# A change to a kernel

A Trainium2 kernel in raw Bass for eight cores. Each change is traced through the code before it is run; then its result is given, and at the end why.

## The inputs

The reference program's inputs, by name, type and shape, before any split over the cores:

~~~text
x: float32 [16, 64, 512]
ctx_4096: float32 [16, 64, 512]
mask_1x1xSxS2_bk0: bool [1, 1, 64, 64]
L0_ffn_weight: float32 [512, 512]
L0_ffn_bias: float32 [512]
L0_ffn_centroids: float32 [64, 512]
L0_ffn_assignments: int32 [512]
L1_xattn_Wq: float32 [512, 4096]
L1_xattn_Wk: float32 [512, 1024]
L1_xattn_Wv: float32 [512, 1024]
L1_xattn_Wo: float32 [4096, 512]
L1_xattn_q_norm_w: float32 [128]
L1_xattn_k_norm_w: float32 [128]
L1_ffn_W: float32 [512, 512]
L1_ffn_b: float32 [512]
L1_ffn_A: float32 [64, 512]
L1_ffn_B: float32 [512, 64]
L1_ffn_gate_w: float32 [4, 512]
L1_ffn_gate_b: float32 [4]
L2_xattn_Wq: float32 [512, 4096]
L2_xattn_Wk: float32 [512, 1024]
L2_xattn_Wv: float32 [512, 1024]
L2_xattn_Wo: float32 [4096, 512]
L2_ffn_W_gate: float32 [1376, 512]
L2_ffn_W_up: float32 [1376, 512]
L2_ffn_W_down: float32 [512, 1376]
L3_ffn_gate_w: int32 [512, 1792]
L3_ffn_gate_z: int32 [4, 1792]
L3_ffn_gate_s: float32 [4, 1792]
L3_ffn_up_w: int32 [512, 1792]
L3_ffn_up_z: int32 [4, 1792]
L3_ffn_up_s: float32 [4, 1792]
L3_ffn_down_w: int32 [1792, 512]
L3_ffn_down_z: int32 [14, 512]
L3_ffn_down_s: float32 [14, 512]
~~~

## The kernel

This version passes the check below. Parts that the changes do not touch are left out, as marked.

~~~python
from contextlib import ExitStack
import numpy as np
import concourse.bass as bass
from concourse import mybir
F32 = mybir.dt.float32
F32R = mybir.dt.float32r
BF16 = mybir.dt.bfloat16
I32 = mybir.dt.int32
U8 = mybir.dt.uint8
ALU = mybir.AluOpType
ACT = mybir.ActivationFunctionType
AX = mybir.AxisListType
P = 128
CORES = 8
B, C, N = 16, 64, 512
D = N
KT = D // P
T = B * C
NT = T // P
BATCHES = P // C
NC = 64
HG, HD, GROUPS = 4, 128, 8
FF = 1376
FQ = 1792
QT = FQ // P
UP = 32
RANKS = (0, 8, 16, 32, 64)
MR, RG = RANKS[-1], RANKS[-1] + 4
# ... lines 29 to 45 stand in the diff
        nothing = lambda eng, *more: None
        self.scalar = self.vector = self.gpsimd = self.tensor = self.vector_last = nothing
        self.sync = nothing
        self.beside = lambda eng, g: None
        self.steps_scalar = self.steps_vector = self.steps_tensor = self.steps_gpsimd = lambda eng, *more: {}
        self.scalar_early = self.vector_early = nothing
class Order:
    def __init__(self, eng, sem):
        self.eng, self.sem, self.count = eng, sem, 0
    def link(self, ins):
        ins.then_inc(self.sem, 1)
        self.count += 1
        self.eng.wait_ge(self.sem, self.count)
def run(schedule, parts):
    for step, i in schedule:
        if step in parts:
            parts[step](i)
# ... lines 63 to 67 left out
    for _ in range(3):
# ... lines 69 to 74 left out
def row_statistics(m, ve, order, x):
    order.link(ve.bn_stats(m.stats[:, :], x))
    order.link(ve.bn_aggr(m.mean_var[:, :], m.stats[:, :]))
    order.link(ve.tensor_scalar(m.var[:, :], m.mean_var[:, 1:2], EPS_LN, None, ALU.add))
def row_scales(m, ve, order):
    rsqrt(ve, order, m.rstd[:, :], m.var[:, :], m.bits[:, 0:1], m.half[:, 0:1], m.tmp[:, 0:1])
def scaled_rows(m, ve, dst, x):
    return ve.tensor_scalar(dst, x, m.mean_var[:, 0:1], m.rstd[:, 0:1], ALU.subtract, ALU.mult)
def normalise(m, ve, order, dst, x):
    row_statistics(m, ve, order, x)
    row_scales(m, ve, order)
    return scaled_rows(m, ve, dst, x)
def centre(m, ve, order, dst, x):
    row_statistics(m, ve, order, x)
    return ve.tensor_scalar(dst, x, m.mean_var[:, 0:1], None, ALU.subtract)
def normed(layer):
# ... lines 91 to 169 stand in the diff
        self.scope = ctx
# ... lines 171 to 177 stand in the diff
        self.bits = self.sb("rsqrt_bits", [P, 8], I32)
        self.half, self.tmp = self.sb("rsqrt_half", [P, 8]), self.sb("rsqrt_tmp", [P, 8])
        self.ones_row, self.ones_col = self.sb("ones_row", [1, P]), self.sb("ones_col", [P, 1])
        self.ps = [ctx.enter_context(nc.psum_tensor(f"bank{i}", [P, 512], F32)) for i in range(8)]
# ... lines 182 to 188 stand in the diff
        self.stream = Stream(self)
        self.qn, self.kn = self.sb("q_rows", [P, HG, HD]), self.sb("k_rows", [P, 2, HD])
        self.qT, self.kT = self.sb("qT", [P, BATCHES, HG, C]), self.sb("kT", [P, 2, P])
        self.v = self.sb("v_rows", [P, 2, 2, HD])
        self.prob, self.pT = self.sb("probs", [P, 4, P]), self.sb("probsT", [P, 512])
        self.o = self.sb("heads", [P, HG, BATCHES, C])
        self.group_sems = {h: self.sem(f"group_{h}") for h in (
            "q", "kv", "projected", "v_copied", "q_ready", "k_ready", "q_turned", "k_turned", "qT_copied", "kT_copied",
            "scores", "exp", "rtotal", "probs_gpsimd", "probs_vector", "probs_turned", "probT_copied", "heads", "heads_copied")}
    def sb(self, name, shape, dt=F32):
        return self.scope.enter_context(self.nc.sbuf_tensor(f"sb_{name}", shape, dt))
    def sem(self, name):
        return self.ctx.enter_context(self.nc.semaphore(name))
def turn_tokens(m, pe, layer, bank):
    pe.wait_ge(m.s_xn, normed(layer))
    for k in range(KT):
        last = pe.transpose(m.ps[bank][:, k * P:(k + 1) * P], m.xn[:, k * P:(k + 1) * P], m.ident[:, :])
# ... lines 206 to 216 stand in the diff
def context_and_clusters(m, beside):
    ph = Phase()
    SCALE, THRESHOLD, SHARPNESS = 1.0 / 8.0, 0.01, 10.0
    STEPS = BATCHES * KT
    BUFFERS = 2 * BATCHES
# ... lines 222 to 229 stand in the diff
    prob = [m.qn.rearrange("p h d -> p (h d)"), m.qT.rearrange("p b h r -> p (b h r)"), m.xn]
    pT = [m.prob, m.pT.rearrange("p (k n) -> p k n", k=KT)]
    nb = m.sb("l0_nbias", [P, 3])
    tot, rt = m.sb("l0_total", [P, 2, STEPS]), m.sb("l0_rtotal", [P, STEPS])
# ... lines 234 to 236 left out
    bias = m.sb("c0_bias", [1, D])
    dmx, dtot = m.sb("c0_max", [P, 1]), m.sb("c0_total", [P, 1])
    hits, qsel = m.sb("c0_hits", [P, NC]), m.sb("c0_row_hit", [P, 1])
    owner, ownerf = m.sb("c0_owner", [NC, D], I32), m.sb("c0_owner_f", [NC, D])
    mine, minef = m.sb("c0_partition", [NC, 1], I32), m.sb("c0_partition_f", [NC, 1])
    onehot, need = m.sb("c0_onehot", [NC, D]), m.sb("c0_needed", [NC, 1])
# ... lines 243 to 247 left out
    dense_sb = m.sb("c0_dense", [P, D])
    s_rows = [m.sem(f"l0_rows_loaded_{u}") for u in range(2)]
    s_batch = [m.sem(f"l0_batch_loaded_{u}") for u in range(BUFFERS)]
    s_high, s_low = m.sem("l0_high_parts"), m.sem("l0_low_parts")
    s_iota = m.sem("c0_iota")
    s_xn, s_score, s_nb, s_exp = m.sem("l0_xn"), m.sem("l0_scores"), m.sem("l0_nbias"), m.sem("l0_exp")
    s_turn, s_pT, s_val = m.sem("l0_probT"), [m.sem(f"l0_probT_copied_{u}") for u in range(2)], m.sem("l0_out")
    s_onorm, s_oT = m.sem("l0_out_normed"), m.sem("l0_out_turned")
    s_xn2, s_x2t, s_x2T = m.sem("c0_xn"), m.sem("c0_xn_turned"), m.sem("c0_xT")
    s_dot, s_shift, s_cexp, s_hits = m.sem("c0_dots"), m.sem("c0_shifted"), m.sem("c0_exp"), m.sem("c0_hits")
    s_cnt, s_miss, s_nmiss, s_flag = m.sem("c0_count"), m.sem("c0_missing_ready"), m.sem("c0_missing_sum"), m.sem("c0_flag")
    s_densec = m.sem("c0_dense_copied")
    s_dense, s_chitb, s_col, s_qsel = m.sem("c0_dense"), m.sem("c0_hit_wide"), m.sem("c0_column"), m.sem("c0_row_hit")
# ... lines 261 to 267 stand in the diff
        eng.dma_start(x2[u][:, :], m.d["x2"][n]).then_inc(s_batch[u], 16)
        eng.dma_start(c2[u][:, :], m.d["ctx2"][n]).then_inc(s_batch[u], 16)
    def load_rows(eng, j):
        u = j % 2
        eng.dma_start(ctxT[u][:, :, :], m.d["ctxT"][j].rearrange("p (k t) -> p k t", k=KT)).then_inc(s_rows[u], 16)
        eng.dma_start(x_rows[u][:, :], m.d["x"][j * P:(j + 1) * P, :]).then_inc(s_rows[u], 16)
    def sync(sp):
        load_batch(sp, 0)
        sp.dma_start(m.ident[:, :], m.d["ident"]).then_inc(m.s_ident, 16)
        for n in range(1, BUFFERS):
            load_batch(sp, n)
        load_rows(sp, 0)
        load_rows(sp, 1)
        sp.dma_start(m.ctxT_own[:, :, :], m.d["ctxT"][0].rearrange("p (k t) -> p k t", k=KT)).then_inc(m.s_const, 16)
        sp.dma_start(cen[:, :, :], m.d["c0_centroids"].rearrange("p (k c) -> p k c", k=KT)).then_inc(m.s_const, 16)
        sp.dma_start(bias[:, :], m.d["c0_bias"]).then_inc(m.s_const, 16)
        sp.dma_start(owner[:, :], m.d["c0_owner"].to_broadcast([NC, D])).then_inc(m.s_const, 16)
    ph.sync = sync
# ... lines 286 to 296 left out
    first = [("norm", (0, 1)), ("split", 0), ("norm", (1, BUFFERS)), ("split", 1)]
# ... lines 298 to 303 left out
    def further(eng, parts, j):
        eng.wait_ge(s_flag, j - 1)
# ... lines 306 to 310 left out
    def gpsimd(pool):
        def split(n):
            u, w = n % 2, n % BUFFERS
            pool.wait_ge(s_high, 2 * n + 1)
            pool.tensor_tensor(cs[u][second_half, :], c2[w][second_half, :], cs[u][second_half, :].bitcast(F32), ALU.subtract).then_inc(s_low, 1)
            pool.wait_ge(s_low, 2 * n + 1)
            pool.wait_ge(s_high, 2 * n + 2)
            pool.tensor_tensor(xs[1][u][:, :], x2[w][:, :], xs[0][u][:, :].bitcast(F32), ALU.subtract).then_inc(s_low, 1)
            pool.wait_ge(s_low, 2 * n + 2)
        parts = dict(split=split)
        run(first, parts)
        pool.iota(mine[:, :], [[0, 1]], base=0, channel_multiplier=1).then_inc(s_iota, 1)
        further(pool, parts, 2)
    ph.gpsimd = gpsimd
    def scalar(act):
# ... lines 326 to 329 left out
        def split(n):
# ... lines 331 to 344 left out
        def turn(s):
            if s % 2 == 0:
                act.wait_ge(s_turn, s + 1)
                if s >= 2:
                    act.wait_ge(s_val, s - 1)
                act.activation(pT[0][:, :, :], pT_ps[0][:, :].rearrange("p (k n) -> p k n", k=KT), ACT.Copy).then_inc(s_pT[0], 1)
# ... lines 351 to 364 left out
        parts = dict(load=load, split=split, scores=scores, turn=turn, xturn=xturn, dots=dots, dense=dense)
# ... lines 366 to 368 left out
    ph.scalar = scalar
    def vector(ve, after):
        order = Order(ve, s_order)
# ... lines 372 to 391 left out
        def split(n):
# ... lines 393 to 398 left out
        def turn(s):
            if s % 2 == 1:
                ve.wait_ge(s_turn, s + 1)
                if s >= 2:
                    ve.wait_ge(s_val, s - 1)
                ve.tensor_copy(pT[1][:, :, :], pT_ps[1][:, :].rearrange("p (k n) -> p k n", k=KT)).then_inc(s_pT[1], 1)
# ... lines 405 to 449 left out
        parts = dict(norm=norm, split=split, scores=scores, turn=turn, onorm=onorm, oturn=oturn, scales=scales, rows=rows, dots=dots,
# ... lines 451 to 460 left out
    ph.vector = vector
    def tensor(pe):
# ... lines 463 to 473 left out
        def turn(s):
            pe.wait_ge(s_exp, s + 1)
            if s == 0:
                pe.wait_ge(m.s_ident, 16)
            if s >= 2:
                pe.wait_ge(s_pT[s % 2], s // 2)
            for k in range(KT):
                last = pe.transpose(pT_ps[s % 2][:, k * P:(k + 1) * P], prob[s % SB][:, k * P:(k + 1) * P], m.ident[:, :])
            last.then_inc(s_turn, 1)
        def values(s):
            j, b, r = s // STEPS, s % STEPS // KT, s % KT
            if s % STEPS == 0:
                pe.wait_ge(s_rows[j % 2], 32 * (j // 2 + 1))
                if j:
                    pe.wait_ge(s_onorm, j)
            pe.wait_ge(s_pT[s % 2], s // 2 + 1)
            for k in range(KT):
                last = pe.matmul(o_ps[:, r * P + b * C:r * P + (b + 1) * C], pT[s % 2][:, k, :],
                                 ctxT[j % 2][:, k, b * C:(b + 1) * C], start=(k == 0), stop=(k == KT - 1))
            last.then_inc(s_val, 1)
# ... lines 494 to 525 left out
        parts = dict(scores=scores, turn=turn, values=values, oturn=oturn, xturn=xturn, dots=dots, dense=dense, count=count, check=check)
# ... lines 527 to 532 left out
    ph.tensor = tensor
    return ph
def attention(m, rotary, n, layer, beside):
    ph = Phase()
    G = GROUPS
    KV = 2 * HD
    KEYS = C if rotary else P
# ... lines 540 to 544 left out
    _, kv_ps, qT_ps, kT_ps, s_ps, pT_ps, o_ps, y_ps = m.ps
    q_ps = [y_ps if g == 1 else m.ps[0] for g in range(G)]
    S = lambda h: m.sem(f"{n}_{h}")
# ... lines 548 to 563 left out
    else:
# ... lines 565 to 569 left out
        s_kvT = S("kvT_ready")
    w_d = m.d[f"{n}_w"]
    queries = lambda g: [("q_first", g), ("q", g)]
    schedule = [("kv", 0), *queries(0), ("use_q", 0)] if rotary else [*queries(0), ("use_q", 0), ("kv", 0)]
    schedule += [*queries(1), ("turn_q", 0), ("turn_k", 0), ("use_q", 1), ("scores", 0), ("kv", 1), ("turn_p", 0), ("heads", 0)]
    for g in range(1, G):
        schedule += [("turn_q", g), ("turn_k", g)]
        schedule += [("q_first", g + 1)] if g + 1 < G else []
        schedule += [("scores", g)]
        schedule += [("q", g + 1), ("use_q", g + 1), ("kv", g + 1)] if g + 1 < G else [("project", g - 1)]
        schedule += [("keys_turn", 0)] if g + 1 == G else []
        schedule += [("turn_p", g)]
        schedule += [("keys_exp", 0)] if g + 2 == G else []
# ... lines 583 to 589 stand in the diff
    def stream():
        for step, g in schedule:
            first, last = {"q_first": (0, None), "q": (PIECE, s_q), "kv": (2 * PIECE, s_kv), "project": (3 * PIECE, s_wo)}.get(step, (0, None))
# ... lines 593 to 599 stand in the diff
        if rotary:
            sp.dma_start(cosk[:, :], m.d["cosk"]).then_inc(s_tab, 16)
            sp.dma_start(sink[:, :], m.d["sink"]).then_inc(s_tab, 16)
            for b in range(BATCHES):
                sp.dma_start(mask_in[b * C:(b + 1) * C, :], m.d["mask"]).then_inc(s_tab, 16)
        else:
            sp.dma_start(nw[:, :], m.d[f"{n}_norm_w"]).then_inc(s_tab, 16)
    ph.sync = sync
    def scalar_first(act):
        act.wait_ge(m.s_const, 64)
        for b in range(BATCHES):
            act.activation(kvT[:, :, b, 0, :], m.ctxT_own[:, :, b * C:(b + 1) * C], ACT.Copy).then_inc(s_kvT, 1)
    ph.scalar_first = scalar_first
    def over_total(eng, j):
        return eng.tensor_tensor(prob[:, j, :], prob[:, j, :], rt[:, j].unsqueeze(2).broadcast_to([P, 2, KEYS]), ALU.mult)
    def gpsimd(pool):
        def use_q(g):
            if rotary:
                pool.wait_ge(s_rot, g + 1)
                if g:
                    pool.wait_ge(s_qt, base + g)
                pool.tensor_tensor(qn[:, :, :], qa[:, :, :], qb[:, :, :], ALU.add).then_inc(s_qn, 1)
        def scores(g):
            pool.wait_ge(s_rt, base + g + 1)
            over_total(pool, slice(2, 4)).then_inc(s_pn, 1)
            beside.beside(pool, g)
        run(ph.schedule, dict(use_q=use_q, scores=scores, **beside.steps_gpsimd(pool)))
    ph.gpsimd = gpsimd
    def scalar(act):
        if not rotary:
            act.wait_ge(m.s_xT, turned(layer))
            for b in range(BATCHES):
                act.activation(kvT[:, :, b, 1, :], m.xT[:, :, b * C:(b + 1) * C], ACT.Copy).then_inc(s_kvT, 1)
        def use_q(g):
            if not rotary:
# ... lines 635 to 637 left out
                act.activation(sq[:, 0:HG, :], q_ps[g][:, :].rearrange("p (h d) -> p h d", h=HG), ACT.Square).then_inc(s_sq, 1)
        def kv(g):
# ... lines 640 to 642 left out
            else:
                src = kv_ps[:, :].rearrange("p (b w) -> p b w", b=2)
# ... lines 645 to 672 left out
        def turn_p(g):
            cols = 4 * KEYS
# ... lines 675 to 678 left out
        run(ph.schedule, dict(use_q=use_q, kv=kv, turn_q=turn_q, turn_k=turn_k, scores=scores, turn_p=turn_p, **beside.steps_scalar(act)))
        keep_turned(m, act, layer + 1, 0)
    ph.scalar = scalar
# ... lines 682 to 690 left out
    ph.vector_early = vector_early
    def vector(ve, order):
# ... lines 693 to 701 left out
        low, high = slice(0, half), slice(half, HD)
        def use_q(g):
            if rotary:
                src = q_ps[g][:, :].rearrange("p (h d) -> p h d", h=HG)
# ... lines 706 to 735 left out
        def scores(g):
# ... lines 737 to 739 left out
            if rotary:
                ve.wait_ge(s_th, g + 1)
                ve.tensor_tensor(prob[:, :, :], prob[:, :, :], mask[:, :].unsqueeze(1).broadcast_to([P, 4, KEYS]), ALU.add).then_inc(s_mk, 1)
# ... lines 743 to 751 left out
            over_total(ve, slice(0, 2)).then_inc(s_pv, 1)
        def heads(g):
# ... lines 754 to 756 left out
            src = o_ps[:, :].rearrange("p (b h r) -> p b h r", b=BATCHES, h=HG)
            ve.tensor_copy(o[:, :, :, :].rearrange("p h b r -> p b h r"), src).then_inc(s_oc, 1)
        run(ph.schedule, dict(use_q=use_q, kv=kv, scores=scores, heads=heads, **beside.steps_vector(ve, order)))
        ve.wait_ge(s_wo, base + G)
        order.link(ve.tensor_tensor(m.x_own[:, :], m.x_own[:, :], y_ps[:, :], ALU.add))
        (centre if rotary else normalise)(m, ve, order, m.xn[:, :], m.x_own[:, :]).then_inc(m.s_xn, 1)
        beside.vector_last(ve, order)
# ... lines 764 to 773 stand in the diff
            elif g > 1:
                pe.wait_ge(s_rot if rotary else s_qn, (0 if rotary else base) + g)
            queries_of(g, (0, 1)).then_inc(m.s_half, 1)
        def q(g):
            queries_of(g, (2, 3)).then_inc(s_q, 1)
        def kv(g):
# ... lines 780 to 787 left out
            for b in range(1 if rotary else BATCHES):
                for k in range(KT):
                    rows = m.ctxT_own[:, k, :] if rotary else kvT[:, k, b, :, :].rearrange("p s r -> p (s r)")
# ... lines 791 to 809 left out
        def scores(g):
# ... lines 811 to 814 left out
            for b in range(BATCHES):
                for hp in range(2):
                    at = hp * 2 + b if rotary else b * 2 + hp
# ... lines 818 to 820 left out
        def turn_p(g):
# ... lines 822 to 825 left out
            for j in range(2 if rotary else 4):
                src = prob[:, 2 * j:2 * j + 2, :].rearrange("p b k -> p (b k)") if rotary else prob[:, j, :]
# ... lines 828 to 843 left out
        def project(g):
            pe.wait_ge(s_oc, base + g + 1)
            for h in range(HG):
                if h % 2 == 0:
                    w = m.stream.plain(pe, f"{n}_wo{g}_{h // 2}")
                c = slice(h % 2 * D, (h % 2 + 1) * D)
                last = pe.matmul(y_ps[:, :], o[:, h, :, :].rearrange("p b r -> p (b r)"), w[:, c],
                                 start=(g == 0 and h == 0), stop=(g == G - 1 and h == HG - 1))
                if h == 1:
                    last.then_inc(m.s_half, 1)
            last.then_inc(s_wo, 1)
        run(ph.schedule[1:] if rotary else ph.schedule, dict(q_first=q_first, q=q, kv=kv, turn_q=turn_q, turn_k=turn_k, scores=scores, turn_p=turn_p, heads=heads, project=project, **beside.steps_tensor(pe)))
        turn_tokens(m, pe, layer + 1, 0)
    ph.tensor = tensor
    return ph
def ranked_linear(m, after):
    ph = Phase()
    ag, bb, gb = m.sb("r1_a_gate", [P, KT, RG]), m.sb("r1_b", [MR + 1, D]), m.sb("r1_gate_b", [P, 4])
# ... lines 862 to 864 left out
    hg_ps, y_ps, rT_ps = m.ps[1], m.ps[2], m.ps[3]
    S = lambda h: m.sem(f"r1_{h}")
    s_small, s_init, s_hg, s_nb, s_ex, s_rk, s_rT, s_rc, s_y, s_w = (S(h) for h in (
# ... lines 868 to 874 stand in the diff
        sp.dma_start(bb[:, :], m.d["r1_b"]).then_inc(s_small, 16)
        sp.dma_start(gb[:, :], m.d["r1_gate_b"].to_broadcast([P, 4])).then_inc(s_small, 16)
    ph.sync = sync
    def scalar(act):
# ... lines 879 to 881 left out
        act.activation(rT[0:MR, :], rT_ps[0:MR, 0:P], ACT.Copy).then_inc(s_rc, 1)
        keep_turned(m, act, 4, 5)
    ph.scalar = scalar
    def vector(ve, order):
# ... lines 886 to 905 left out
        ve.wait_ge(s_y, 1)
        order.link(ve.tensor_tensor(m.x_own[:, :], m.x_own[:, :], y_ps[:, :], ALU.add))
        centre(m, ve, order, m.xn[:, :], m.x_own[:, :]).then_inc(m.s_xn, 1)
    ph.vector = vector
    def tensor(pe):
        pe.wait_ge(m.s_xT, turned(3))
# ... lines 912 to 919 left out
        last.then_inc(s_w, 1)
# ... lines 921 to 924 left out
        pe.matmul(y_ps[:, :], rT[:, :], bb[:, :], start=False, stop=True).then_inc(s_y, 1)
        after.tensor(pe, early=True)
        turn_tokens(m, pe, 4, 5)
    ph.tensor = tensor
    return ph
def gated_feedforward(m, beside):
    ph = Phase()
    chunks = [(c, min(512, FF - c)) for c in range(0, FF, 512)]
    blocks = [(i, min(P, FF - i)) for i in range(0, FF, P)]
# ... lines 934 to 944 stand in the diff
        return [f"f2_{step}{c}_{h}" for h in range(2 if step in ("gate", "up") else len(pairs(c)))] if step != "turn" else []
    def stream():
        for step, c in schedule:
            names = pieces(step, c)
            for h, name in enumerate(names):
                ends = {"gate": s_g, "up": s_u, "down": s_y}[step]
                used = (ends, c + 1) if h + 1 == len(names) else next_half(m)
                if step == "down":
# ... lines 953 to 976 stand in the diff
            w = chunks[c][1]
            act.wait_ge(s_g, c + 1)
            if c >= 2:
                act.wait_ge(s_hid, c - 1)
            if c == 0:
                act.wait_ge(s_scales, 1)
# ... lines 983 to 995 stand in the diff
            at, w = chunks[c]
# ... lines 997 to 1049 stand in the diff
    ph = Phase()
    ek, ekT = m.sb("n3_k_exp", [P, D]), m.sb("n3_kT", [P, KT, P])
    HEADS = P // 8
    kvm = m.sb("n3_kv_heads", [P, P + HEADS])
    blocks, eq = m.sb("n3_blocks", [P, P]), m.v.rearrange("p a b d -> p (a b d)")
# ... lines 1055 to 1061 stand in the diff
    def load(sp):
        sp.dma_start(blocks[:, :], m.d["blocks"]).then_inc(s_in, 16)
        sp.dma_start(ctx[:, :], m.d["ctx"]).then_inc(s_in, 16)
    ph.load = load
    def steps_scalar(act):
        def keys_exp(_):
            act.wait_ge(s_nb, 1)
            act.activation(ek[:, :], ctx[:, :], ACT.Exp, bias=nb[:, 0:1], accum_out=tot[:, :]).then_inc(s_ek, 1)
        def keys_turn(_):
            act.wait_ge(s_kt, 1)
            act.activation(ekT[:, :, :], kT_ps[:, :].rearrange("p (k c) -> p k c", k=KT), ACT.Copy).then_inc(s_kT, 1)
        return dict(keys_exp=keys_exp, keys_turn=keys_turn)
    ph.steps_scalar = steps_scalar
    def steps_vector(ve, order):
        def keys(_):
            ve.wait_ge(s_in, 32)
            order.link(ve.tensor_reduce(mx[:, :], ctx[:, :], AX.X, ALU.max))
            ve.tensor_scalar(nb[:, :], mx[:, :], -1.0, None, ALU.mult).then_inc(s_nb, 1)
        return dict(keys=keys)
    ph.steps_vector = steps_vector
    def vector_masked(ve, order):
# ... lines 1083 to 1085 left out
        ve.tensor_copy(kvm[:, P:P + HEADS], blocks[:, :].rearrange("p (h e) -> p h e", h=HEADS)[:, :, 0]).then_inc(s_kvm, 1)
        ve.scalar_tensor_tensor(kvm[:, 0:P], kv_ps[:, 0:P], rt[:, 0:1], blocks[:, :], ALU.mult, ALU.mult).then_inc(s_kvm, 1)
    ph.vector_masked = vector_masked
    def steps_tensor(pe):
# ... lines 1090 to 1094 left out
        def keys_values(_):
# ... lines 1096 to 1099 left out
        return dict(keys_turn=keys_turn, keys_values=keys_values)
    ph.steps_tensor = steps_tensor
# ... lines 1102 to 1104 left out
    ph.scalar = scalar
    def vector(ve, order):
        beside.vector_early(ve)
        for h in range(2):
            ks = slice(2 * h, 2 * h + 2)
            src = yT_ps[h][:, 0:2 * (P + HEADS)].rearrange("p (k n) -> p k n", k=2)
# ... lines 1111 to 1119 left out
    ph.vector = vector
# ... lines 1121 to 1134 left out
    ph.tensor = tensor
    return ph
def quantised_feedforward(m):
    ph = Phase()
# ... lines 1139 to 1141 left out
    xT, rem, out_acc = m.xT, m.qn, m.prob
    xp = [m.sb(f"f3_x_part_{i}", [P, KT, P], BF16) for i in range(PARTS)]
    in_group = m.sb("f3_in_group", [P, QT, UP + KT])
    xs, hs = m.sb("f3_x_sums", [UP + KT, 2, P]), m.sb("f3_hidden_sums", [QT, P])
# ... lines 1146 to 1151 left out
    LAG = 4
    sil = m.sb("f3_silu", [P, 2, P])
    hid, hrem = (m.sb(f"f3_{h}", [P, DEEP, P]) for h in ("hidden", "hidden_rest"))
    hp = [m.sb(f"f3_hidden_part_{i}", [P, DEEP, P], BF16) for i in range(PARTS)]
    scaled = [a.rearrange("p b h r -> p (b h) r").rearrange("p (g x) r -> p g (x r)", g=KT) for a in (m.qT,)] + [m.pT[:, :].rearrange("p (g t) -> p g t", g=KT)]
    g_ps, u_ps, corr_ps, d_ps = m.ps[0:2], m.ps[2:4], m.ps[4], m.ps[5:7]
    misc_ps = m.ps[7]
    S = lambda h: m.sem(f"f3_{h}")
    s_w = [S(f"w_loaded_{i}") for i in range((QT + 3) // 4)]
    s_small, s_sz = S("small_loaded"), S("scale_zero_ready")
    s_parts, s_rem, s_xs, s_xsc = S("x_parts"), S("x_rest"), S("x_sums"), S("x_sums_copied")
    s_g, s_u, s_acc, s_sil, s_hid, s_hp0, s_hp1, s_hp2, s_hrem = (S(h) for h in (
# ... lines 1164 to 1167 left out
    s_d, s_dacc, s_hs, s_hsc, s_y = (S(h) for h in ("down", "down_scaled", "hidden_sums", "hidden_sums_copied", "y"))
# ... lines 1169 to 1171 left out
    ph.clear = clear
# ... lines 1173 to 1175 left out
        for dst, src in ((sgu[:, :, :, :], m.d["f3_scales"].rearrange("p (j t g) -> p j t g", j=2, t=QT)),
                         (sd[:, :, :], m.d["f3_down_scales"].rearrange("p (k g) -> p k g", k=KT)),
                         (sz[gate_rows, :], m.d["f3_gate_scale_rows"]), (sz_z[gate_rows, :], m.d["f3_gate_zero_rows"]),
                         (sz[up_rows, :], m.d["f3_up_scale_rows"]), (sz_z[up_rows, :], m.d["f3_up_zero_rows"]),
                         (in_group[:, :, :], m.d["f3_in_group"].rearrange("p (t g) -> p t g", t=QT)),
                         (szd[:, :], m.d["f3_down_scale_rows"]), (szd_z[:, :], m.d["f3_down_zero_rows"])):
            sp.dma_start(dst, src).then_inc(s_small, 16)
    ph.load = load
    def load_weights(pool, i):
        pool.dma_start(w[:, 2 * i:2 * i + 2, :], m.d["f3_w"][2 * i:2 * i + 2].rearrange("t p n -> p t n")).then_inc(s_w[i // 2], 16)
    ph.load_weights = load_weights
    schedule = []
    schedule = [("zero", 0)]
# ... lines 1189 to 1194 left out
    def gpsimd(pool):
        def gate_up(t):
            u = t % 2
            pool.wait_ge(s_us, t + 1)
            pool.tensor_tensor(scaled[u][:, 0:2, :], scaled[u][:, 0:2, :], scaled[u][:, 2:4, :], ALU.add).then_inc(s_add, 1)
            pool.wait_ge(s_add, 3 * t + 1)
            pool.tensor_tensor(scaled[u][:, 0, :], scaled[u][:, 0, :], scaled[u][:, 1, :], ALU.add).then_inc(s_add, 1)
            pool.wait_ge(s_add, 3 * t + 2)
            pool.tensor_tensor(acc[:, u, 1, :], acc[:, u, 1, :], scaled[u][:, 0, :], ALU.add).then_inc(s_add, 1)
        def hidden(t):
            w = t % DEEP
            pool.wait_ge(s_hp0, t + 1)
            pool.tensor_tensor(hrem[:, w, :], hid[:, w, :], hp[0][:, w, :], ALU.subtract).then_inc(s_hrem, 1)
        def last_parts(t):
            w = t % DEEP
            pool.wait_ge(s_hp1, t + 1)
            pool.tensor_tensor(hp[2][:, w, :], hrem[:, w, :], hp[1][:, w, :], ALU.subtract).then_inc(s_hp2, 1)
        run(schedule, dict(gate_up=gate_up, hidden=hidden, last_parts=last_parts))
    ph.gpsimd = gpsimd
    def scalar(act):
        act.wait_ge(m.s_turned, turned(7))
        src = m.ps[0][:, :].rearrange("p (k t) -> p k t", k=KT)
# ... lines 1217 to 1239 left out
        def hidden(t):
# ... lines 1241 to 1249 left out
        run(schedule, dict(zero=zero, gate_up=gate_up, hidden=hidden, last_parts=last_parts))
        act.wait_ge(s_hs, QT)
        act.activation(hs[:, :], misc_ps[0:QT, P:2 * P], ACT.Copy).then_inc(s_hsc, 1)
    ph.scalar = scalar
    def scale_zeros(ve, i):
        ve.wait_ge(s_small, 144)
        dst, zero = ((sz[0:KT, :], sz_z[0:KT, :]), (sz[UP:UP + KT, :], sz_z[UP:UP + KT, :]), (szd[:, :], szd_z[:, :]))[i]
        ve.scalar_tensor_tensor(dst, zero, -1.0, dst, ALU.mult, ALU.mult).then_inc(s_sz, 1)
    ph.scale_zeros = scale_zeros
    def vector(ve, order):
# ... lines 1260 to 1265 left out
        def gate_up(t):
# ... lines 1267 to 1270 left out
            before = t - LAG
            if before >= 0:
                ve.wait_ge(s_d, before + 1)
            for g in range(KT):
                gate = ve.scalar_tensor_tensor(a, g_ps[u][:, g * P:(g + 1) * P], sgu[:, 0, t, g:g + 1], a, ALU.mult, ALU.add)
# ... lines 1276 to 1280 left out
        def hidden(t):
# ... lines 1282 to 1287 left out
        def add_down(t, k):
            a, ps = out_acc[:, k, :], d_ps[t % 2][:, k * P:(k + 1) * P]
# ... lines 1290 to 1298 left out
        def down(t):
# ... lines 1300 to 1303 left out
        run(schedule, dict(gate_up=gate_up, hidden=hidden, down=down))
        ve.wait_ge(s_y, 1)
        ve.tensor_tensor(m.x_own[:, :], m.x_own[:, :], m.ps[1][:, :], ALU.add).then_inc(m.s_x, 1)
    ph.vector = vector
    def tensor(pe):
# ... lines 1309 to 1334 left out
        def down(t):
# ... lines 1336 to 1346 left out
        run(schedule, dict(zero=zero, gate_up=gate_up, down=down))
# ... lines 1348 to 1353 left out
        last.then_inc(s_y, 1)
    ph.tensor = tensor
    return ph
def build(nc, dram, out):
    with ExitStack() as ctx:
        m = Memory(nc, ctx, dram)
        m.f3_w = m.sb("f3_w", [P, QT, 3 * D], BF16)
        s_stored = m.sem("stored")
        beside, beside_first, beside_latent, beside_gated, beside_linear = (Phase() for _ in range(5))
        rotary = attention(m, True, "a2", 4, beside)
        with ExitStack() as m.scope:
            first, latent, ranked = context_and_clusters(m, beside_first), attention(m, False, "a1", 2, beside_latent), ranked_linear(m, rotary)
        m.scope = ctx
        gated, linear, quantised = gated_feedforward(m, beside_gated), linear_attention(m, beside_linear), quantised_feedforward(m)
        for layer in (first, latent, ranked, rotary, gated):
            layer.stream()
# ... lines 1370 to 1373 left out
        beside_latent.beside, beside_latent.vector_early = beside_gpsimd, rotary.vector_early
        def clear_late(pool, g):
            if g == 0:
                quantised.clear(pool)
        beside.beside = clear_late
        def load_late(sp):
            sp.wait_ge(m.group_sems["q"], GROUPS + 1)
# ... lines 1381 to 1402 stand in the diff
        layers = [first, latent, ranked, rotary, gated, linear, quantised]
        block = ctx.enter_context(nc.Block())
        @block.sync
        def _(sp):
            for layer in layers:
                layer.sync(sp)
            m.stream.load(sp)
            sp.wait_ge(m.s_x, 1)
            sp.dma_start(out, m.x_own[:, :]).then_inc(s_stored, 16)
            sp.wait_ge(s_stored, 16)
        @block.scalar
        def _(act):
# ... lines 1415 to 1417 left out
        def _(ve):
# ... lines 1419 to 1424 left out
        def _(pool):
# ... lines 1426 to 1428 left out
        def _(pe):
# ... lines 1430 to 1432 left out
def lay_out(v):
# ... lines 1434 to 1441 left out
    for name, layer in (("a1", "L1"), ("a2", "L2")):
# ... lines 1443 to 1454 left out
    gate, up, down = a["L2_ffn_W_gate"].T, a["L2_ffn_W_up"].T, a["L2_ffn_W_down"].T
# ... lines 1456 to 1476 left out
    for core in range(CORES):
# ... lines 1478 to 1493 left out
~~~

## The check

Each version is built for the chip and then run in the instruction-level simulator with its race detector on. The run must end, and the outputs must be finite and agree with the reference within bounds. A version can fail by a data race, a semaphore race, a deadlock, NaN or inf, wrong values, a read of memory that it has not written, or a refusal by the build. The simulator fills memory that was never written with NaN and refuses most reads of bytes that still belong to an earlier tile. The race detector takes semaphore waits and drains, with what follows from them, as order. Queue order serves between TensorE's matmuls and transposes, except in the row-tile case below; on another engine it does not order a compute instruction's write after an earlier compute instruction's read, whatever the distance. It also counts as data races, when nothing orders them, two engines on one PSUM bank and 32-partition quadrant, reads included; two matmuls from different row tiles of one tiling mode into one bank and quadrant; and two Pool instructions in which different Q7 cores both read or both write the same 16 partitions, the cores being counted from each operand's start partition. A wait on an engine's compute instruction covers its earlier compute instructions. Most reads of SBUF or PSUM bytes last written under another tensor's name are refused, padding included.

## Change 1, to the kernel above

~~~diff
--- before.py
+++ after.py
@@ -29,17 +29,10 @@
 EPS_LN = 1e-5
 MAGIC = 0x5F3759DF
 PIECE = 2 * D
-RAW, SPLIT = 8, 4
-AHEAD = SPLIT - 1
-def first_products(m, pe, layer, ps, ks, w, width, wait):
-    columns = [slice(i * width, (i + 1) * width) for i in range(len(ks))]
-    for k, c in zip(ks, columns):
-        pe.matmul(ps, m.xh[:, k, :], w[0][:, c], start=(k == 0), stop=False)
-        pe.matmul(ps, m.xh[:, k, :], w[1][:, c], start=False, stop=False)
-    if wait:
-        pe.wait_ge(m.s_xl, low_ready(layer))
-    for k, c in zip(ks, columns):
-        last = pe.matmul(ps, m.xl[:, k, :], w[0][:, c], start=False, stop=(k == KT - 1))
+RAW = 8
+def products(m, pe, ps, ks, w, width):
+    for i, k in enumerate(ks):
+        last = pe.matmul(ps, m.xT[:, k, :], w[:, i * width:(i + 1) * width], start=(k == 0), stop=(k == KT - 1))
     return last
 class Phase:
     def __init__(self):
@@ -91,79 +84,28 @@
     return layer - 1
 def turned(layer):
     return (2, 3, 4, 5, 7).index(layer) + 1
-SPLIT_LAYERS = (5,)
-def low_ready(layer):
-    return SPLIT_LAYERS.index(layer) + 1
 class Piece:
     def __init__(self, rows, cols, src, used):
         self.rows, self.cols, self.src, self.used = slice(0, rows), slice(0, cols), src, used
-        self.k, self.low, self.low_ready = None, {}, {}
 class Stream:
     def __init__(self, m):
         self.raw = [m.sb(f"weights_{i}", [P, PIECE]) for i in range(RAW)]
-        self.hi = [m.sb(f"weights_high_{i}", [P, PIECE], F32R) for i in range(SPLIT)]
-        self.lo = [m.sb(f"weights_low_{i}", [P, PIECE], F32R) for i in range(SPLIT)]
         self.loaded = [m.sem(f"weights_{i}_loaded") for i in range(RAW)]
-        self.s_high = m.sem("weights_high")
-        self.s_low = {e: m.sem(f"weights_low_{e}") for e in ("vector", "gpsimd")}
-        self.order, self.splits, self.at, self.between = [], [], {}, {}
-    def add(self, name, rows, cols, src, used, split=True, by_vector=0.375):
+        self.order, self.at, self.between = [], {}, {}
+    def add(self, name, rows, cols, src, used):
         self.at[name] = len(self.order)
-        piece = Piece(rows, cols, src, used)
-        self.order.append(piece)
-        if split:
-            piece.k = k = len(self.splits)
-            self.splits.append(piece)
-            mid = int(by_vector * cols)
-            piece.low = {e: c for e, c in (("vector", slice(0, mid)), ("gpsimd", slice(mid, cols))) if c.start < c.stop}
-            piece.low_ready = {e: (self.s_low[e], sum(e in q.low for q in self.splits)) for e in piece.low}
-    def wait_loaded(self, eng, n):
-        eng.wait_ge(self.loaded[n % RAW], 16 * (n // RAW + 1))
+        self.order.append(Piece(rows, cols, src, used))
     def load(self, sp):
         for n, piece in enumerate(self.order):
             if n in self.between:
                 self.between[n](sp)
             if n >= RAW:
-                former = self.order[n - RAW]
-                for done in [former.used] if former.k is None else former.low_ready.values():
-                    sp.wait_ge(*done)
+                sp.wait_ge(*self.order[n - RAW].used)
             sp.dma_start(self.raw[n % RAW][piece.rows, piece.cols], piece.src).then_inc(self.loaded[n % RAW], 16)
     def plain(self, pe, name):
         n = self.at[name]
-        self.wait_loaded(pe, n)
+        pe.wait_ge(self.loaded[n % RAW], 16 * (n // RAW + 1))
         return self.raw[n % RAW]
-    def high(self, act, k):
-        if k < len(self.splits):
-            piece = self.splits[k]
-            n = self.order.index(piece)
-            self.wait_loaded(act, n)
-            if k >= SPLIT:
-                act.wait_ge(*self.splits[k - SPLIT].used)
-            act.activation(self.hi[k % SPLIT][piece.rows, piece.cols], self.raw[n % RAW][piece.rows, piece.cols], ACT.Copy).then_inc(self.s_high, 1)
-    def low(self, eng, who, k):
-        if k < len(self.splits) and who in self.splits[k].low:
-            piece = self.splits[k]
-            n = self.order.index(piece)
-            eng.wait_ge(self.s_high, k + 1)
-            r, c = piece.rows, piece.low[who]
-            eng.tensor_tensor(self.lo[k % SPLIT][r, c], self.raw[n % RAW][r, c], self.hi[k % SPLIT][r, c].bitcast(F32),
-                              ALU.subtract).then_inc(self.s_low[who], 1)
-    def parts(self, pe, name):
-        piece = self.order[self.at[name]]
-        for done in piece.low_ready.values():
-            pe.wait_ge(*done)
-        return self.hi[piece.k % SPLIT], self.lo[piece.k % SPLIT]
-    def with_splits(self, schedule, pieces, before=0):
-        out = []
-        for step, i in schedule:
-            ks = [self.order[self.at[name]].k for name in pieces(step, i)]
-            splits = [("split", k + AHEAD) for k in ks]
-            out += splits[:before] + [(step, i)] + splits[before:]
-        return out
-def split_product(pe, ps, x, w, start, stop):
-    pe.matmul(ps, x[0], w[0], start=start, stop=False)
-    pe.matmul(ps, x[0], w[1], start=False, stop=False)
-    return pe.matmul(ps, x[1], w[0], start=False, stop=stop)
 class Memory:
     def __init__(self, nc, ctx, dram):
         self.nc, self.ctx, self.d = nc, ctx, dram
@@ -171,7 +113,6 @@
         self.ctxT_own = self.sb("ctx_turned_own", [P, KT, P])
         self.xn = self.sb("x_normed", [P, D])
         self.xT = self.sb("x_normed_turned", [P, KT, P])
-        self.xh, self.xl = (self.sb(f"x_turned_{h}", [P, KT, P], F32R) for h in ("high", "low"))
         self.ident = self.sb("ident", [P, P])
         self.stats, self.mean_var = self.sb("ln_stats", [P, 6]), self.sb("ln_mean_var", [P, 2])
         self.var, self.rstd = self.sb("ln_var", [P, 1]), self.sb("ln_rstd", [P, 1])
@@ -182,7 +123,6 @@
         self.s_const, self.s_ident, self.s_ones = self.sem("constants_loaded"), self.sem("ident_loaded"), self.sem("ones_ready")
         self.s_order = self.sem("vector_order")
         self.s_xn, self.s_turned, self.s_xT = self.sem("x_normed"), self.sem("x_turned"), self.sem("xT_ready")
-        self.s_xl = self.sem("x_turned_low_ready")
         self.s_x, self.s_half = self.sem("x_final"), self.sem("first_half_used")
         self.halves = 0
         self.x_own, self.s_own = self.sb("x_own", [P, D]), self.sem("x_own_ready")
@@ -206,11 +146,7 @@
     last.then_inc(m.s_turned, 1)
 def keep_turned(m, act, layer, bank):
     act.wait_ge(m.s_turned, turned(layer))
-    dst = m.xh if layer in SPLIT_LAYERS else m.xT
-    act.activation(dst[:, :, :], m.ps[bank][:, :].rearrange("p (k t) -> p k t", k=KT), ACT.Copy).then_inc(m.s_xT, 1)
-def keep_low(m, ve, layer, bank):
-    ve.wait_ge(m.s_xT, turned(layer))
-    ve.tensor_tensor(m.xl[:, :, :], m.ps[bank][:, :].rearrange("p (k t) -> p k t", k=KT), m.xh[:, :, :].bitcast(F32), ALU.subtract).then_inc(m.s_xl, 1)
+    act.activation(m.xT[:, :, :], m.ps[bank][:, :].rearrange("p (k t) -> p k t", k=KT), ACT.Copy).then_inc(m.s_xT, 1)
 def next_half(m):
     m.halves += 1
     return m.s_half, m.halves
@@ -222,8 +158,8 @@
     x_rows = [m.sb(f"l0_x_rows_{u}", [P, D]) for u in range(2)]
     ctxT = [m.sb(f"l0_ctx_turned_{u}", [P, KT, P]) for u in range(2)]
     x2, c2 = ([m.sb(f"l0_{h}_twice_{u}", [P, D]) for u in range(BUFFERS)] for h in ("x", "ctx"))
-    xs = [[w[:, 0:D] for w in parts[0:2]] for parts in (m.stream.hi, m.stream.lo)]
-    cs = [w[:, 0:D] for w in m.stream.hi[2:4]]
+    xs = [[m.sb(f"l0_x_{h}_{u}", [P, D], F32R) for u in range(2)] for h in ("high", "low")]
+    cs = [m.sb(f"l0_ctx_split_{u}", [P, D], F32R) for u in range(2)]
     first_half, second_half = slice(0, C), slice(C, P)
     stats, mean_var = m.sb("l0_stats", [P, BUFFERS, 6]), m.sb("l0_mean_var", [P, BUFFERS, 2])
     var, rstd = m.sb("l0_var", [P, BUFFERS]), m.sb("l0_rstd", [P, BUFFERS])
@@ -261,7 +197,7 @@
     s_oown, s_order = m.sem("c0_owner_ready"), m.sem("l0_vector_order")
     def stream():
         for h in range(2):
-            m.stream.add(f"c0_w{h}", P, PIECE, m.d["c0_w"][:, h * PIECE:(h + 1) * PIECE], (s_dense, 1), split=False)
+            m.stream.add(f"c0_w{h}", P, PIECE, m.d["c0_w"][:, h * PIECE:(h + 1) * PIECE], (s_dense, 1))
     ph.stream = stream
     def load_batch(eng, n):
         u = n % BUFFERS
@@ -583,7 +519,7 @@
         schedule += [("project", g - 1)] if g + 1 < G else []
         schedule += [("heads", g)]
         schedule += [("keys", 0)] if g + 3 == G else []
-    schedule += [("keys_values", 0), ("ahead", 0), ("project", G - 1)]
+    schedule += [("keys_values", 0), ("project", G - 1)]
     def pieces(step, g):
         return {"q_first": [f"{n}_wq{g}_0"], "q": [f"{n}_wq{g}_1"], "kv": [f"{n}_wkv{g}"],
                 "project": [f"{n}_wo{g}_0", f"{n}_wo{g}_1"]}.get(step, [])
@@ -593,7 +529,7 @@
             names = pieces(step, g)
             for h, name in enumerate(names):
                 used = (last, base + g + 1) if last and h + 1 == len(names) else next_half(m)
-                m.stream.add(name, P, PIECE, w_d[g][:, first + h * PIECE:first + (h + 1) * PIECE], used, split=False)
+                m.stream.add(name, P, PIECE, w_d[g][:, first + h * PIECE:first + (h + 1) * PIECE], used)
         ph.schedule = schedule
     ph.stream = stream
     def sync(sp):
@@ -764,10 +700,7 @@
     ph.vector = vector
     def tensor(pe, early=False):
         def queries_of(g, ks):
-            w = m.stream.plain(pe, f"{n}_wq{g}_{ks[0] // 2}")
-            for i, k in enumerate(ks):
-                last = pe.matmul(q_ps[g][:, :], m.xT[:, k, :], w[:, i * D:(i + 1) * D], start=(k == 0), stop=(k == KT - 1))
-            return last
+            return products(m, pe, q_ps[g][:, :], ks, m.stream.plain(pe, f"{n}_wq{g}_{ks[0] // 2}"), D)
         def q_first(g):
             if g == 0:
                 pe.wait_ge(m.s_xT, turned(layer))
@@ -868,7 +801,7 @@
         "small_loaded", "init", "hg", "nbest", "exp", "ranked", "rankedT", "rankedT_copied", "y", "w_used"))
     def stream():
         for h in range(2):
-            m.stream.add(f"r1_w{h}", P, PIECE, m.d["r1_w"][:, h * PIECE:(h + 1) * PIECE], (s_w, 1), split=False)
+            m.stream.add(f"r1_w{h}", P, PIECE, m.d["r1_w"][:, h * PIECE:(h + 1) * PIECE], (s_w, 1))
     ph.stream = stream
     def sync(sp):
         sp.dma_start(ag[:, :, :], m.d["r1_a_gate"].rearrange("p (k n) -> p k n", k=KT)).then_inc(s_small, 16)
@@ -934,11 +867,11 @@
     PER = 512 // P
     sil = [m.sb(f"f2_silu_{u}", [P, 512]) for u in range(2)]
     hid = m.sb("f2_hidden", [P, FF])
-    hTh, hTl = (m.sb(f"f2_hiddenT_{h}", [P, len(blocks), P], F32R) for h in ("high", "low"))
+    hT = m.sb("f2_hiddenT", [P, len(blocks), P])
     g_ps, u_ps, hT_ps, y_ps = m.ps[1:3], m.ps[3:5], m.ps[5:7], m.ps[7]
     S = lambda h: m.sem(f"f2_{h}")
-    s_g, s_u, s_sil, s_hid, s_ht, s_hT, s_y = (S(h) for h in ("gate", "up", "silu", "hidden", "hidden_turned", "hiddenT_high", "y"))
-    s_hTl, s_scales = S("hiddenT_low"), S("row_scales")
+    s_g, s_u, s_sil, s_hid, s_ht, s_hT, s_y = (S(h) for h in ("gate", "up", "silu", "hidden", "hidden_turned", "hiddenT_copied", "y"))
+    s_scales = S("row_scales")
     pairs = lambda c: [blocks[b:min(b + 2, c * PER + PER)] for b in range(c * PER, min(len(blocks), (c + 1) * PER), 2)]
     schedule = [("gate", 0), ("up", 0), ("gate", 1), ("up", 1), ("turn", 0), ("gate", 2), ("up", 2), ("turn", 1), ("down", 0), ("down", 1), ("turn", 2), ("down", 2)]
     def pieces(step, c):
@@ -953,24 +886,23 @@
                     pair = pairs(c)[h]
                     b = c * PER + 2 * h
                     if pair[-1][1] == P:
-                        m.stream.add(name, P, len(pair) * D, m.d["f2_down"][:, b * D:(b + len(pair)) * D], used, by_vector=0.625)
+                        m.stream.add(name, P, len(pair) * D, m.d["f2_down"][:, b * D:(b + len(pair)) * D], used)
                     else:
                         assert len(pair) == 1
-                        m.stream.add(name, pair[0][1], D, m.d["f2_down_rest"], used, by_vector=0.625)
+                        m.stream.add(name, pair[0][1], D, m.d["f2_down_rest"], used)
                 else:
                     at, width = chunks[c]
                     first = KT * at + h * KT // 2 * width
-                    m.stream.add(name, P, KT // 2 * width, m.d[f"f2_{step}"][:, first:first + KT // 2 * width], used, by_vector=0.625)
-        ph.schedule = m.stream.with_splits(schedule, pieces, before=1)
+                    m.stream.add(name, P, KT // 2 * width, m.d[f"f2_{step}"][:, first:first + KT // 2 * width], used)
     ph.stream = stream
-    def turned_blocks(c, dst):
+    def turned_blocks(c):
         mine = blocks[c * PER:(c + 1) * PER]
         full = sum(rows == P for _, rows in mine)
         first = c * PER
-        out = [(dst[:, first:first + full, :], hT_ps[c % 2][:, 0:full * P].rearrange("p (b t) -> p b t", t=P))]
+        out = [(hT[:, first:first + full, :], hT_ps[c % 2][:, 0:full * P].rearrange("p (b t) -> p b t", t=P))]
         if full < len(mine):
             rows = mine[-1][1]
-            out += [(dst[0:rows, first + full, :], hT_ps[c % 2][0:rows, full * P:(full + 1) * P])]
+            out += [(hT[0:rows, first + full, :], hT_ps[c % 2][0:rows, full * P:(full + 1) * P])]
         return out
     def scalar(act):
         def gate(c):
@@ -983,13 +915,12 @@
             act.activation(sil[c % 2][:, 0:w], g_ps[c % 2][:, 0:w], ACT.Silu, scale=m.rstd[:, 0:1]).then_inc(s_sil, 1)
         def turn(c):
             act.wait_ge(s_ht, c + 1)
-            for dst, src in turned_blocks(c, hTh):
+            for dst, src in turned_blocks(c):
                 last = act.activation(dst, src, ACT.Copy)
             last.then_inc(s_hT, 1)
-        run(ph.schedule, dict(gate=gate, turn=turn, split=lambda k: m.stream.high(act, k)))
+        run(schedule, dict(gate=gate, turn=turn))
     ph.scalar = scalar
     def vector(ve, order):
-        keep_low(m, ve, 5, 0)
         row_scales(m, ve, order)
         ve.sem_inc(s_scales, 1)
         def up(c):
@@ -997,53 +928,43 @@
             ve.wait_ge(s_sil, c + 1)
             ve.wait_ge(s_u, c + 1)
             ve.scalar_tensor_tensor(hid[:, at:at + w], u_ps[c % 2][:, 0:w], m.rstd[:, 0:1], sil[c % 2][:, 0:w], ALU.mult, ALU.mult).then_inc(s_hid, 1)
-        def turn(c):
-            ve.wait_ge(s_hT, c + 1)
-            for (low, src), (high, _) in zip(turned_blocks(c, hTl), turned_blocks(c, hTh)):
-                last = ve.tensor_tensor(low, src, high.bitcast(F32), ALU.subtract)
-            last.then_inc(s_hTl, 1)
         def down(c):
             beside.beside(ve, c)
-        run(ph.schedule, dict(up=up, turn=turn, down=down, split=lambda k: m.stream.low(ve, "vector", k)))
+        run(schedule, dict(up=up, down=down))
         ve.wait_ge(s_y, len(chunks))
         order.link(ve.tensor_tensor(m.x_own[:, :], m.x_own[:, :], y_ps[:, :], ALU.add))
         normalise(m, ve, order, m.xn[:, :], m.x_own[:, :]).then_inc(m.s_xn, 1)
     ph.vector = vector
-    def gpsimd(pool):
-        run(ph.schedule, dict(split=lambda k: m.stream.low(pool, "gpsimd", k)))
-    ph.gpsimd = gpsimd
     def tensor(pe):
         pe.wait_ge(m.s_xT, turned(5))
-        def products(c, name, ps, done):
+        def project(c, name, ps, done):
             w = chunks[c][1]
             if c >= 2:
                 pe.wait_ge(s_hid, c - 1)
             for h in range(2):
-                parts = m.stream.parts(pe, f"{name}{c}_{h}")
-                last = first_products(m, pe, 5, ps[c % 2][:, 0:w], (2 * h, 2 * h + 1), parts, w, name == "f2_gate" and c == 0 and h == 0)
+                last = products(m, pe, ps[c % 2][:, 0:w], (2 * h, 2 * h + 1), m.stream.plain(pe, f"{name}{c}_{h}"), w)
                 last.then_inc(*((done, 1) if h else (m.s_half, 1)))
         def gate(c):
-            products(c, "f2_gate", g_ps, s_g)
+            project(c, "f2_gate", g_ps, s_g)
         def up(c):
-            products(c, "f2_up", u_ps, s_u)
+            project(c, "f2_up", u_ps, s_u)
         def turn(c):
             pe.wait_ge(s_hid, c + 1)
             if c >= 2:
-                pe.wait_ge(s_hTl, c - 1)
+                pe.wait_ge(s_hT, c - 1)
             for at, (i, rows) in enumerate(blocks[c * PER:(c + 1) * PER]):
                 last = pe.transpose(hT_ps[c % 2][0:rows, at * P:(at + 1) * P], hid[:, i:i + rows], m.ident[:, :])
             last.then_inc(s_ht, 1)
         def down(c):
-            pe.wait_ge(s_hTl, c + 1)
+            pe.wait_ge(s_hT, c + 1)
             for h, pair in enumerate(pairs(c)):
-                hi, lo = m.stream.parts(pe, f"f2_down{c}_{h}")
+                w = m.stream.plain(pe, f"f2_down{c}_{h}")
                 for at, (_, rows) in enumerate(pair):
                     b = c * PER + 2 * h + at
                     cols = slice(at * D, (at + 1) * D)
-                    last = split_product(pe, y_ps[:, :], (hTh[0:rows, b, :], hTl[0:rows, b, :]), (hi[0:rows, cols], lo[0:rows, cols]),
-                                         b == 0, b == len(blocks) - 1)
+                    last = pe.matmul(y_ps[:, :], hT[0:rows, b, :], w[0:rows, cols], start=(b == 0), stop=(b == len(blocks) - 1))
                 last.then_inc(*((s_y, 1) if h + 1 == len(pairs(c)) else (m.s_half, 1)))
-        run(ph.schedule, dict(gate=gate, up=up, turn=turn, down=down))
+        run(schedule, dict(gate=gate, up=up, turn=turn, down=down))
     ph.tensor = tensor
     return ph
 def linear_attention(m, beside):
@@ -1055,7 +976,7 @@
     mx, nb, tot, rt = (m.sb(f"n3_{h}", [P, 1]) for h in ("max", "nbias", "total", "rtotal"))
     rden, y = m.kn[:, 0, 0:KT * HEADS].rearrange("p (k h) -> p k h", k=KT), m.pT[:, :].rearrange("p (k h e) -> p k h e", k=KT, h=HEADS)
     ctx = m.sb("n3_ctx", [P, D])
-    kT_ps, kv_ps, y_ps, yT_ps = m.ps[1], m.ps[2], m.ps[2], m.ps[3:5]
+    kT_ps, kv_ps, y_ps, yT_ps = m.ps[1], m.ps[5], m.ps[2], m.ps[3:5]
     S = lambda h: m.sem(f"n3_{h}")
     s_in, s_nb, s_ek, s_kt, s_kT, s_kv, s_kvm, s_eq, s_yT, s_yn, s_y = (S(h) for h in (
         "loaded", "nbias", "k_exp", "k_turned", "kT_copied", "kv", "kv_masked", "q_exp", "yT", "y_over_den", "y"))
@@ -1381,22 +1302,7 @@
             linear.load(sp)
             quantised.load(sp)
         m.stream.between[m.stream.at["a2_wq0_1"] + RAW] = load_late
-        def ahead_scalar(act):
-            def ahead(_):
-                for k in range(AHEAD):
-                    m.stream.high(act, k)
-            return dict(ahead=ahead, **linear.steps_scalar(act))
-        def ahead_vector(ve, order):
-            def ahead(_):
-                for k in range(AHEAD):
-                    m.stream.low(ve, "vector", k)
-            return dict(ahead=ahead, **linear.steps_vector(ve, order))
-        def ahead_gpsimd(pool):
-            def ahead(_):
-                for k in range(AHEAD):
-                    m.stream.low(pool, "gpsimd", k)
-            return dict(ahead=ahead)
-        beside.steps_scalar, beside.steps_vector, beside.steps_tensor, beside.steps_gpsimd = ahead_scalar, ahead_vector, linear.steps_tensor, ahead_gpsimd
+        beside.steps_scalar, beside.steps_vector, beside.steps_tensor = linear.steps_scalar, linear.steps_vector, linear.steps_tensor
         beside.vector_last = linear.vector_masked
         beside_gated.beside = lambda ve, c: quantised.scale_zeros(ve, c // 2) if c != 1 else None
         beside_linear.vector_early = lambda ve: quantised.scale_zeros(ve, 2)
~~~

### Trace

1. Hunks in order.
 - `first_products`, SPLIT and AHEAD go; `products` does one fp32 matmul per k from `m.xT` and a raw piece.
 - `Stream` loses `hi`, `lo`, `s_high`, `s_low` and the split methods; `load` waits on `used` alone.
 - `Memory` loses `xh`, `xl`, `s_xl`; `keep_turned` always writes `m.xT`; `keep_low` goes.
 - Layer 0: `xs`, `cs` become six scoped F32R [128, 512] tensors.
 - `split=False` arguments, the ("ahead", 0) step and its three helpers go; `queries_of` calls `products`.
 - Feed-forward: one `hT`, plain pieces; its Pool part and Vector's `turn` go.
 - Linear attention: `kv_ps` moves from bank 2 to bank 5.

2. Operands of `products`. `m.xT` and `raw` are F32, as is the PSUM output. Query pieces have width 512: c = 0:512 and 512:1024. `ks` = (0,1) gives start at k=0, (2,3) gives stop at k=3. In the feed-forward the widths are 512, 512, 352, so piece widths are 1024, 1024, 704, equal to the streamed `KT // 2 * width`. For `down`, FF = 1376 gives ten blocks of 128 rows and one of 96. Pairs are (0,1),(2,3); (4,5),(6,7); (8,9),(10). The last uses `hT[0:96, 10, :]` and `w[0:96, 0:512]`, which `f2_down_rest` loads as [96, 512]. start falls at b=0 and stop at b=10. All legal.

3. Who writes `hT` before its first read? ACT `turn(c)` copies `turned_blocks(c)`; c=0 fills blocks 0–3, c=1 blocks 4–7, c=2 blocks 8–9 and rows 0:96 of block 10. The last copy increments `s_hT`, covering the earlier one. PE `down(c)` waits `s_hT >= c+1`. Rows 96:128 of block 10 are unwritten and unread.

4. Does PE overwrite `hT_ps` early? `turn(2)` reuses bank 5 and waits `s_hT >= 1`, which is ACT's read in turn 0, now its only reader. Turn 1 uses bank 6. Closed.

5. Does a raw slot get reloaded while read? `sp.wait_ge(*self.order[n - RAW].used)` names the PE matmul. Gate: half 0 gives `m.s_half`, half 1 `s_g`; up likewise with `s_u`. Down: first pair `m.s_half`, second `s_y` at c+1. The stream assigns exactly those, and both sides walk the same schedule, so the cumulative half numbers agree: 3+3 halves for gate and up, 3 for down. Only PE increments them. The loader needs piece n−8 consumed, while PE consumes in stream order, so no cycle follows. The `plain` wait is 16·(n//8+1) per slot.

6. Removing `keep_low` and its `s_xl` wait takes away an ordering between Vector and PE. What depended on it? After `m.s_xn`, Vector runs `vector_masked`, which reads `kv_ps`. With `kv_ps` in bank 2, `gate(1)` writing `g_ps[1]` = bank 2 could have met that read; bank 5 is now used instead. In the feed-forward bank 5 is `hT_ps[0]`, first written by PE `turn(0)` after `pe.wait_ge(s_hid, c + 1)`. `s_hid` 1 comes from Vector `up(0)`, later in Vector's program than `vector_masked`; a wait on an engine's compute instruction covers its earlier compute instructions. That side closes.

7. Is bank 5 free when `keys_values` writes it? In rotary attention bank 5 is `pT_ps`. PE order is `turn_p` 3, `heads` 3, then `keys_values`. The reader of `pT_ps` is ACT's `turn_p`; Vector's dictionary has no `turn_p`. `heads` multiplies the copied `pT`, so it needs that copy finished; its printed part omits the wait itself. Bank 5 is written next only by `keys_values`. As the Trainium skill states of PSUM, different engines on one bank and quadrant at once collide; the ACT copy precedes the PE write and Vector's read follows it. No collision is shown.

8. Other early writes by PE in the feed-forward, now without `s_xl`. `gate(0)` writes bank 1, formerly rotary `kv_ps` and linear `kT_ps`. ACT's `keys_turn` read precedes `keep_turned`, whose `s_xT` PE awaits; Vector's reads precede `m.s_xn`, which gates the transposes. `up(0)` bank 3, `gate(1)` bank 2 and `up(1)` bank 4 close the same way. Bank 7 was read by the residual add before `s_xn`, and `down(0)` comes later still.

9. `row_scales` now follows `vector_masked` with no `s_xT` wait. It writes `rstd`, `bits`, `half`, `tmp`. Could an earlier Vector read of these be unordered? `centre` links three statistics instructions through `order.link`, each a wait that covers everything before. After those links come the `centre` scaling, which reads `mean_var`, and `vector_masked`, whose printed lines read `kv_ps`, `rt`, `blocks`. None touches the rsqrt buffers. `mean_var` is rewritten only in the closing `normalise`, after further links. `m.var` was linked before `row_scales` reads it.

10. `m.xT` for layer 5: ACT overwrites what rotary queries read. `keep_turned` waits `s_turned` 4, given by transposes that follow all those matmuls on PE; the Trainium skill says matmuls complete in program order. The layer 7 overwrite follows the feed-forward matmuls likewise. The `m.xn` rewrite in the closing `normalise` follows `s_y` 3, later than the transposes.

11. Layer 0 `xs`, `cs`: keep shape [128, 512] F32R and the indexing `xs[h][u]`, `cs[u]`; `second_half` and `.bitcast(F32)` slices stay valid. They are in the inner scope, later reused by feed-forward, linear and quantised tensors. The earliest writes there are `load_late`, after `q` 5, hence after ranked attention's work, and `clear` in rotary's scores step after `s_rt`. Both lie behind PE work that follows layer 0.

12. Space: 8 × 4 KiB of split buffers and 4 KiB of `xh`, `xl` go; 12 KiB comes in the inner scope, and `hT` replaces two. Usage falls at either level.

13. Removed steps: the schedule no longer has "ahead" or "split"; default `gpsimd` is `nothing`, and default `steps_gpsimd` returns an empty dictionary, which unpacks. `row_scales` and `s_scales` remain; ACT `gate(0)` still waits `s_scales` 1. No printed use of a removed name remains.

14. Weighing: fp32 products replace the three-part ones, so values should not worsen. The riskiest new access is `keys_values` and `vector_masked` on bank 5, closed by `pe.wait_ge(s_hid, c + 1)` after it and the `pT` dependence of `heads` before it. The forecast is a pass.

Verdict before the run: it passes the check (chance of passing: 90 in 100).

### Result

The version passed the check. It also gave the right result on a Trainium2 chip.

## Why change 1 passed

A near version failed with a data race:

~~~text
PsumBankConflict: PSUM bank conflict (core 0): PE WRITE(bank2) and the earlier DVE READ(bank2) both use PSUM bank 2, partitions 0-31, and nothing orders them: the earlier instruction is DVE instruction #461 and engine PE is only synchronized with DVE instructions through #458.
[cut]
~~~

From that version to this one:

~~~diff
--- before.py
+++ after.py
@@ -977,5 +977,5 @@
     rden, y = m.kn[:, 0, 0:KT * HEADS].rearrange("p (k h) -> p k h", k=KT), m.pT[:, :].rearrange("p (k h e) -> p k h e", k=KT, h=HEADS)
     ctx = m.sb("n3_ctx", [P, D])
-    kT_ps, kv_ps, y_ps, yT_ps = m.ps[1], m.ps[2], m.ps[2], m.ps[3:5]
+    kT_ps, kv_ps, y_ps, yT_ps = m.ps[1], m.ps[5], m.ps[2], m.ps[3:5]
     S = lambda h: m.sem(f"n3_{h}")
     s_in, s_nb, s_ek, s_kt, s_kT, s_kv, s_kvm, s_eq, s_yT, s_yn, s_y = (S(h) for h in (
~~~

The riskiest place is the Vector read of `kv_ps` in `vector_masked`, which comes after the `m.s_xn` increment that releases PE into the rotary attention's closing transposes and the feed-forward. The change removes `keep_low`, and with it PE's wait on `m.s_xl`. That wait, on a later Vector instruction, had covered this read before `gate(1)`.

With `kv_ps` in `m.ps[2]`, the next PE writer of bank 2 after `keys_values` is `gate(1)`, since `g_ps` is `m.ps[1:3]` and the printed steps between write banks 7, 0, 1 and 3. For `c = 1` it waits on nothing newer from Vector. The message fits: PE knows DVE through #458, likely the increment of `m.s_xn`, while the read is #461, likely the `scalar_tensor_tensor` on `kv_ps`; the ids do not name the lines.

The line `kT_ps, kv_ps, y_ps, yT_ps = m.ps[1], m.ps[5], m.ps[2], m.ps[3:5]` moves the read to bank 5. PE first writes that bank again in `turn(0)`, after `pe.wait_ge(s_hid, c + 1)`, met by `up(0)`, a later Vector instruction. The deciding rule, that two engines on one bank and quadrant need an order, stands in the check and in the Trainium skill's page on PSUM.

The trace in hindsight. The forecast was right, and step 6 decided it: it found the bank 2 conflict and the `s_hid` wait that covers bank 5. Two steps carry wrong counts, neither decisive. Step 7, "`turn_p` 3, `heads` 3": `G = GROUPS` is 8, so the last group is 7. Step 11, "after `q` 5": `load_late` waits for `GROUPS + 1`, which is 9. The same step speaks of ranked attention, but the code has a latent attention and a `ranked_linear`. Steps 7 and 9 rest partly on left-out lines: the wait in `heads`, and the first lines of `vector_masked`. The passing run raises no conflict on bank 5 and no race on the rsqrt buffers; the correct result on the chip settles the values there.

To carry over. When a change removes a wait between two engines, list every earlier access that the wait also covered, PSUM banks under all their names included, and find for each the next wait before the other engine writes that bank.
